# A change to a kernel

A Trainium2 kernel in raw Bass. Each change is traced through the code before it is run; then its result is given, and at the end why.

## The inputs

From the reference program:

~~~python
kernel_name = 'mk_cond_resid_d4_seqx_r8_5b4a4c'
~~~

The reference program's inputs, by name, type and shape:

~~~text
x: float32 [8, 128, 512]
itok_B_0_15: int32 [8]
itok_B_0_7: int32 [8]
itok_B_0_4: int32 [8]
itok_B_2_6: int32 [8]
L0_cond_weight: float32 [16, 512, 512]
L1_cond_W: float32 [512, 512]
L1_cond_Wr: float32 [8, 512]
L1_cond_A: float32 [8, 16, 512]
L1_cond_B: float32 [8, 512, 16]
L2_cond_weight: float32 [512, 512]
L2_cond_bias: float32 [512]
L2_cond_lora_A: float32 [5, 512, 32]
L2_cond_lora_B: float32 [512, 32]
L3_cond_W_gate: float32 [1376, 512]
L3_cond_W_up: float32 [1376, 512]
L3_cond_W_down: float32 [512, 1376]
L3_cond_A_gate: float32 [1, 16, 16, 512]
L3_cond_B_gate: float32 [1, 16, 1376, 16]
L3_cond_A_up: float32 [1, 16, 16, 512]
L3_cond_B_up: float32 [1, 16, 1376, 16]
L3_cond_A_down: float32 [1, 16, 16, 1376]
L3_cond_B_down: float32 [1, 16, 512, 16]
~~~

## The kernel

This version passes the check below. Parts that the changes do not touch are left out, as marked.

~~~python
from contextlib import ExitStack
import concourse.bass as bass
from concourse import mybir
F32 = mybir.dt.float32
F32R = mybir.dt.float32r
I32 = mybir.dt.int32
U32 = mybir.dt.uint32
ALU = mybir.AluOpType
ACT = mybir.ActivationFunctionType
P = 128
B, S, D = 8, 128, 512
C = D // P
T = B * S
H = 2
HB = B // H
HT = T // H
E, R = 8, 16
ER = E * R
TM1 = ER + E
R2 = 32
RG = 2 * R
FC = 11
LANG_BIAS = 5.0
SCALING1 = 2.0
SCALING = 0.5
BANK = 512
KC = C - 1
WARM_UP = 9
W0_RING = 3
ACT_RING = 8
PAIRS = FC // 2
STEPS = 2 * PAIRS + 1
A11, A12, A22, S1, S2, S3, S4 = range(7)
def bass_four_residual_layers(nc, xT, ids0, ids1, ids2, ids3, w0, w1, aw1, b1, w2, a2, b2, bias2,
                              wgu, agu, sel, bgu, wd, ad, bd, out):
    ctx = ExitStack()
    with ctx:
        base = (nc.sbuf_base + 31) // 32 * 32
        def at(name, off, shape, dt=F32):
            return nc.alloc_sbuf_tensor_at(name, [P, *shape], dt, offset=base + off)
        KB = 1024
        o_xf, o_xb, o_act = 0, 16 * KB, 48 * KB
# ... lines 43 to 46 left out
        o_wgu = 136 * KB
        o_raw = o_wgu + 16 * KB
        o_slot2 = o_raw + 16 * KB
        o_bst = o_slot2 + 8 * KB
        o_tp = o_bst + 8 * KB
        o_ad = o_tp + 8 * KB
# ... lines 53 to 85 left out
        part = [[at(f"part{g}_{k}", o_act + (72 + 8 * g + 2 * k) * KB, [HT]) for k in range(4)] for g in range(2)]
        act_f = at("act_f", o_act + 24 * KB, [FC, T])
        ad_raw = at("ad_raw", o_ad, [B, FC, R])
        td_st = at("td_st", o_act + 68 * KB, [T], F32R)
        td_sb = at("td_sb", o_wgu + 12 * KB, [H, S])
        td_sel = at("td_sel", o_ad + 10 * KB, [2, P])
        bd_raw = at("bd_raw", o_tp, [B // 2, D])
        bd_st = at("bd_st", o_bst, [B // 2, D], F32R)
        wd_raw = at("wd_raw", o_raw, [C, FC, P])
        wd_hl = at("wd_hl", o_xb, [FC, 2, C, P], F32R)
        act_hl = [at(f"act_hl{i}", off, [2, HT], F32R) for i, off in enumerate(
            [o_act + 12 * KB, o_act + 16 * KB, o_act + 20 * KB, o_wgu, o_wgu + 4 * KB, o_wgu + 8 * KB,
             o_act + 72 * KB, o_act + 76 * KB])]
        m = [o_misc]
        def own(name, shape, dt=F32):
            n = 4
            for k in shape:
                n *= k
            t = at(name, m[0], shape, dt)
            m[0] += (n + 31) // 32 * 32
            return t
# ... lines 107 to 112 left out
        lang_i = own("lang_i", [B], I32)
        lang_f = own("lang_f", [B])
        iota_e = own("iota_e", [E])
        w1_raw = at("w1_raw", m[0], [C, C, P])
        wc = [at("wc_up", o_wgu, [2, 7, 2, P], F32R), own("wc_gate", [2, 7, 2, P], F32R)]
        assert base + m[0] <= nc.sbuf_usable_end, (base + m[0], nc.sbuf_usable_end)
        m[0] = o_wgu + 15 * KB
        lang_bias = own("lang_bias", [B, E])
# ... lines 121 to 129 left out
        bank = [ctx.enter_context(nc.psum_tensor(f"bank{i}", [P, BANK], F32)) for i in range(8)]
        def sem(name):
            return ctx.enter_context(nc.semaphore(name))
# ... lines 133 to 142 left out
        wd_in = [sem(f"wd_in{o}") for o in range(C)]
# ... lines 144 to 147 left out
        td_sel_step, td_banks_zeroed = sem("td_sel_step"), sem("td_banks_zeroed")
# ... lines 149 to 154 left out
        c11_ready, c12_ready, c21_ready, c22_ready = (sem(n) for n in (
            "c11_ready", "c12_ready", "c21_ready", "c22_ready"))
        part_copied, c_added = [sem("gate_part_copied"), sem("up_part_copied")], sem("c_added")
        xt_formed, xt_hi, xt_lo = sem("xt_formed"), sem("xt_hi"), sem("xt_lo")
        s_formed, wc_hi, wc_lo = sem("s_formed"), sem("wc_hi"), sem("wc_lo")
        wd_hi, wd_lo = sem("wd_hi"), sem("wd_lo")
        td_tm, td_done, down_done = sem("td_tm"), sem("td_done"), sem("down_done")
        act_used = sem("act_used")
        w0_hi, y0_copied, x1_hi = sem("w0_hi"), sem("y0_copied"), sem("x1_hi")
        w12_hi, gap_exp, hg_hi = sem("w12_hi"), sem("gap_exp"), sem("hg_hi")
        x_hi, t2_hi, t3_copied, t3_hi = sem("x_hi"), sem("t2_hi"), sem("t3_copied"), sem("t3_hi")
        t3_sel_step = sem("t3_sel_step")
        sel_copied, t2_uv_hi, td_copied = sem("sel_copied"), sem("t2_uv_hi"), sem("td_copied")
        bgu_hi, silu_done, act_hi = sem("bgu_hi"), sem("silu_done"), sem("act_hi")
        bd_hi, td_hi = sem("bd_hi"), sem("td_hi")
        w0_lo, x1_sum, x1_lo = sem("w0_lo"), sem("x1_sum"), sem("x1_lo")
        ranks_summed = sem("ranks_summed")
        w12_lo, router_step, gap_ready, h_gated_ready = (sem(n) for n in (
            "w12_lo", "router_step", "gap_ready", "h_gated_ready"))
        hg_lo, x_sum, x_lo = sem("hg_lo"), sem("x_sum"), sem("x_lo")
        t2_lo, t3_lo = sem("t2_lo"), sem("t3_lo")
        t2_uv_lo, hi_lo_copied = sem("t2_uv_lo"), sem("hi_lo_copied")
        bgu_ready, act_mul, act_lo = sem("bgu_ready"), sem("act_mul"), sem("act_lo")
        bd_ready, td_lo, x3_sum = sem("bd_ready"), sem("td_lo"), sem("x3_sum")
        def w0_landed(b):
            return 16 * (b // W0_RING + (b % W0_RING > 0))
        def number(l, h, o):
            return 8 * (l - 1) + C * h + o
        def x_splits(l, h, o):
            return number(l, h, o) + 1 - (2 if (l, h) == (2, 1) else 0)
        def thin1_bank(h, j):
            return bank[4 + j if h == 0 else j]
        def by_batch(tokens):
            return tokens.rearrange("p (b s) -> p b s", s=S)
        def x_f_tokens(o, cols):
            return x_f[:, cols.start // S:cols.stop // S, o]
# ... lines 191 to 214 left out
        def td_block(h, par):
            rows = slice(64 * par, 64 * par + 64)
            dst = td_st[rows, h * HT:(h + 1) * HT].rearrange("p (q b s) -> p q b s", b=2, s=S)
            src = bank[6 + h][rows, 0:2 * S].rearrange("p (q s) -> p q s", s=S)
            return dst[:, :, par], src
        DOWN_PIECES = [(o, slice(h * HT, (h + 1) * HT)) for h in range(H) for o in range(C)][:-1]
        DOWN_PIECES += [(C - 1, slice(first, first + 2 * S)) for first in (T - 4 * S, T - 2 * S)]
        def down_bank(o, cols):
            last = o == C - 1 and cols.start == T - 2 * S
            return bank[0 if last else (o if cols.start < HT else 4 + o)][:, cols.start % HT:(cols.stop - 1) % HT + 1]
        def rows_of(n):
            if n == STEPS - 1:
                return (0, 0), (0, 1)
            return (n // 2 * 2 + 1, n % 2), (n // 2 * 2 + 2, n % 2)
        F_ORDER = [*range(1, FC), 0]
        def raw_slot(fc):
            return F_ORDER.index(fc) % 4
# ... lines 232 to 260 left out
            return [v.rearrange("p c (b s) -> p b c s", s=S) for v in xt_place(k)]
        def xt_place(k):
            return [xb[:, i, 0:2, HT:T] if k == 0 else xt[k - 1][:, i] for i in range(2)]
        def act_piece(i):
            return F_ORDER[i % FC], slice(i // FC * HT, (i // FC + 1) * HT)
        PIECES = H * FC
        C_PART = (0, 2, 3, 1)
        block = ctx.enter_context(nc.Block())
        @block.sync
        def _(sp):
# ... lines 271 to 347 left out
            for b in range(B):
                rows = slice(64 * (b % 2), 64 * (b % 2) + 64)
                sp.dma_start(bd_raw[rows, b // 2], bd[adapter3[b]]).then_inc(bd_in, 16)
            for i, (o, cols) in enumerate(DOWN_PIECES):
                sp.wait_ge(x3_sum, i + 1)
                sp.dma_start(out[o, :, cols].rearrange("p (b s) -> p b s", s=S), x_f_tokens(o, cols)).then_inc(out_sent, 16)
            sp.wait_ge(out_sent, 16 * len(DOWN_PIECES))
        @block.gpsimd
        def _(pool):
            pool.memset(ident[:], 0.0).then_inc(const_step, 1)
            pool.wait_ge(const_step, 1)
            pool.affine_select(out=ident[:], in_=ident[:], compare_op=ALU.not_equal, fill=1.0, base=0,
                               pattern=[[-1, P]], channel_multiplier=1).then_inc(ident_ready, 1)
            pool.iota(iota_e[:], [[1, E]], base=0, channel_multiplier=0,
                      allow_small_or_imprecise_dtypes=True).then_inc(iota_ready, 1)
            pool.wait_ge(l0_tr, B)
            pool.wait_ge(w12_lo, nth["a2"])
            pool.wait_ge(main_done, 8)
            pool.memset(t3_sel[:], 0.0).then_inc(t3_sel_step, 1)
            pool.wait_ge(t3_sel_step, 1)
            pool.wait_ge(sel_in, 16)
            for g in range(2):
                for j in range(HB):
                    rows = slice(32 * j, 32 * j + 32)
                    first = 64 * (j % 2)
                    pool.tensor_copy(t3_sel[rows, g, j // 2, first:first + 64],
                                     sel_raw[rows, g * P:g * P + 64]).then_inc(t3_sel_step, 1)
                pool.wait_ge(t3_sel_step, 1 + HB * (g + 1))
            pool.memset(td_sel[:], 0.0).then_inc(td_sel_step, 1)
            pool.wait_ge(td_sel_step, 1)
            for j in range(HB):
                rows = slice(32 * j, 32 * j + 32)
                first = 64 * (j % 2)
                pool.tensor_copy(td_sel[rows, j // 2, first:first + 64],
                                 sel_raw[rows, 3 * P:3 * P + 64]).then_inc(td_sel_step, 1)
            pool.wait_ge(td_sel_step, 1 + HB)
            pool.wait_ge(sel_copied, 1)
            pool.wait_ge(hi_lo_copied, 1)
            pool.memset(t3_st[:].bitcast(F32), 0.0).then_inc(t3_zeroed, 1)
            def form_s(n):
                for fc, _ in rows_of(n):
                    pool.wait_ge(wgu_in[raw_slot(fc)], 16 * raw_uses(fc))
                if n == 0:
                    pool.wait_ge(l2_tm, H)
                else:
                    pool.wait_ge(wc_lo, 3 * n - 1)
                (a11, a12), (a21, a22) = ((wgu_block(n, i, 0, 2), wgu_block(n, i, 2, C)) for i in range(2))
                pool.tensor_tensor(s_tmp[:, 0], a21, a22, ALU.add).then_inc(s_formed, 1)
                pool.tensor_tensor(s_tmp[:, 2], a11, a21, ALU.subtract).then_inc(s_formed, 1)
                pool.wait_ge(s_formed, 4 * n + 1)
                pool.tensor_tensor(s_tmp[:, 1], s_tmp[:, 0], a11, ALU.subtract).then_inc(s_formed, 1)
                pool.wait_ge(s_formed, 4 * n + 3)
                pool.tensor_tensor(s_tmp[:, 3], a12, s_tmp[:, 1], ALU.subtract).then_inc(s_formed, 1)
            for n in range(STEPS):
                form_s(n)
                if n == 2:
                    pool.wait_ge(t3_done, H)
                    pool.memset(td_st[:].bitcast(F32), 0.0).then_inc(td_zeroed, 1)
        @block.scalar
        def _(act):
            def high(dst, src):
                return act.activation(dst, src, ACT.Copy)
# ... lines 410 to 477 left out
            def wc_high(n, part_of):
                src, hi, _ = wc_views(n, part_of)
                if part_of == 0:
                    if n >= 2:
                        act.wait_ge(c21_ready, n - 1)
                    for fc, _ in rows_of(n):
                        act.wait_ge(wgu_in[raw_slot(fc)], 16 * raw_uses(fc))
                elif part_of == 1:
                    act.wait_ge(s_formed, 4 * (n + 1))
                high(hi, src).then_inc(wc_hi, 1)
            def bgu_high(n, i):
                raw, st = bgu_views(n, i)
                act.wait_ge(bgu_in[bgu_place(n // 2)], bgu_landed(n // 2))
                if n >= 2:
                    act.wait_ge(c22_ready, n - 1)
                elif i == 1:
                    act.wait_ge(main_done, 16)
                high(st, raw).then_inc(bgu_hi, 1)
# ... lines 496 to 525 left out
            def copy_part(n, k):
                done, b = ((p1_done, 0), (p5_done, 2), (p6_done, 0), (p7_done, 0))[k]
                act.wait_ge(done, n + 1)
                if n >= 2:
                    act.wait_ge(silu_done if n % 2 == 0 else act_mul, 4 * (n // 2))
                high(part[n % 2][k][:], bank[4 * (n % 2) + b][:]).then_inc(part_copied[n % 2], 1)
            def silu(p, k):
                i, h = c_place(k)
                fc = rows_of(2 * p)[i][0]
                act.wait_ge(c_added, 8 * p + k + 1)
                act.activation(act_f[:, fc, h * HT:(h + 1) * HT], part[0][C_PART[k]][:], ACT.Silu).then_inc(silu_done, 1)
            def act_high(i):
                f, cols = act_piece(i)
                if i >= ACT_RING:
                    act.wait_ge(act_used, i - ACT_RING + 1)
                high(act_hl[i % ACT_RING][:, 0], act_f[:, f, cols]).then_inc(act_hi, 1)
            def wd_high(f):
                if f == 0:
                    for o in range(C):
                        act.wait_ge(wd_in[o], 16)
                high(wd_hl[:, F_ORDER[f], 0], wd_raw[:, :, F_ORDER[f]]).then_inc(wd_hi, 1)
            def td_copy(h):
                act.wait_ge(td_tm, h + 1)
                high(td_sb[:, h], bank[4 + h][:, 0:S]).then_inc(td_copied, 1)
            def td_high(h):
                act.wait_ge(td_done, h + 1)
                act.wait_ge(td_zeroed, 1)
                for par in range(2):
                    dst, src = td_block(h, par)
                    high(dst, src).then_inc(td_hi, 1)
# ... lines 556 to 574 left out
            for k in (0, 1):
                silu(0, k)
            wc_high(2, 0)
            copy_part(1, 3)
            for k in (2, 3):
                silu(0, k)
            for part_of in (1, 2):
                wc_high(2, part_of)
            for i in range(2):
                bgu_high(2, i)
            for n in range(2, STEPS):
                p, g = divmod(n, 2)
                more = n + 1 < STEPS
# ... lines 588 to 590 left out
                if more:
                    wc_high(n + 1, 0)
                copy_part(n, 0)
                copy_part(n, 1)
                if more:
                    wc_high(n + 1, 1)
                copy_part(n, 2)
                if more:
                    wc_high(n + 1, 2)
                if not more:
# ... lines 601 to 606 left out
                    for i in range(2):
                        bgu_high(n + 1, i)
            silu(PAIRS, 1)
            act.wait_ge(c22_ready, STEPS)
            for i in range(5):
                wd_high(i)
                if i == 0:
                    act.wait_ge(act_mul, 2 * FC)
                act_high(i)
            for h in range(H):
                td_copy(h)
            for i in range(5, FC):
                wd_high(i)
                act_high(i)
                if i == 7:
                    for h in range(H):
                        td_high(h)
            act.wait_ge(bd_in, 16 * B)
            high(bd_st[:], bd_raw[:]).then_inc(bd_hi, 1)
            for i in range(FC, PIECES):
                act_high(i)
        @block.vector
        def _(dve):
            def low(dst, src, hi):
                return dve.tensor_tensor(dst, src, hi.bitcast(F32), ALU.subtract)
# ... lines 632 to 773 left out
            def low_rows(st, raw):
                return dve.scalar_tensor_tensor(out=st, in0=st.bitcast(F32), scalar=lo_rows16[:, 0:1], in1=raw,
                                                op0=ALU.mult, op1=ALU.add)
            def wc_low(n, part_of):
                src, hi, lo = wc_views(n, part_of)
                dve.wait_ge(wc_hi, 3 * n + part_of + 1)
                low(lo, src, hi).then_inc(wc_lo, 1)
            def bgu_low(n, i):
                raw, st = bgu_views(n, i)
                dve.wait_ge(bgu_hi, bgu_count(n, i))
                low_rows(st, raw).then_inc(bgu_ready, 1)
            def form_t(k):
                b11, b12, b21, b22 = (x_f[:, h * HB:(h + 1) * HB, 2 * d:2 * d + 2] for d in range(2) for h in range(H))
                if k == 0:
                    dve.wait_ge(x_sum, number(2, 1, 1) + 1)
                    ins = dve.tensor_tensor(tx[0][:], b12, b11, ALU.subtract)
                elif k == 1:
                    dve.wait_ge(x_sum, number(2, 1, 3) + 1)
                    dve.wait_ge(xt_formed, 1)
                    ins = dve.tensor_tensor(tx[1][:], b22, tx[0][:], ALU.subtract)
                elif k == 2:
                    ins = dve.tensor_tensor(tx[2][:], b22, b12, ALU.subtract)
                else:
                    dve.wait_ge(xt_formed, 2)
                    ins = dve.tensor_tensor(tx[3][:], b21, tx[1][:], ALU.subtract)
                ins.then_inc(xt_formed, 1)
            def xt_low(k):
                hi, lo = xt_views(k)
                dve.wait_ge(xt_hi, k + 1)
                low(lo, tx[k][:], hi).then_inc(xt_lo, 1)
# ... lines 804 to 833 left out
            def add_c(n, k):
                ready, b = ((c11_ready, 1), (c12_ready, 2), (c21_ready, 3), (c22_ready, 0))[k]
                dve.wait_ge(ready, n + 1)
                dve.wait_ge(part_copied[n % 2], parts(n, C_PART[k]))
                dst = part[n % 2][C_PART[k]]
                dve.tensor_tensor(dst[:], bank[4 * (n % 2) + b][:], dst[:], ALU.add).then_inc(c_added, 1)
            def act_product(p, k):
                i, h = c_place(k)
                dst = act_f[:, rows_of(2 * p)[i][0], h * HT:(h + 1) * HT]
                dve.wait_ge(silu_done, 4 * p + k + 1)
                dve.wait_ge(c_added, 8 * p + 4 + k + 1)
                dve.tensor_tensor(dst, part[1][C_PART[k]][:], dst, ALU.mult).then_inc(act_mul, 1)
            def odd_product(h):
                dst = act_f[:, 0, h * HT:(h + 1) * HT]
                dve.wait_ge(silu_done, 4 * PAIRS + h + 1)
                dve.wait_ge(c_added, 8 * PAIRS + 2 + h + 1)
                dve.tensor_tensor(dst, part[0][C_PART[2 + h]][:], dst, ALU.mult).then_inc(act_mul, 1)
            def act_low(i):
                f, cols = act_piece(i)
                dve.wait_ge(act_hi, i + 1)
                low(act_hl[i % ACT_RING][:, 1], act_f[:, f, cols], act_hl[i % ACT_RING][:, 0]).then_inc(act_lo, 1)
            def wd_low(f):
                dve.wait_ge(wd_hi, f + 1)
                fc = F_ORDER[f]
                low(wd_hl[:, fc, 1], wd_raw[:, :, fc], wd_hl[:, fc, 0]).then_inc(wd_lo, 1)
            def zero_td_bank(h):
                dve.wait_ge(c_added, 8 * PAIRS)
                dve.memset(bank[4 + h][:, 0:S], 0.0).then_inc(td_banks_zeroed, 1)
            def td_low(h):
                dve.wait_ge(td_hi, 2 * h + 2)
                for par in range(2):
                    dst, src = td_block(h, par)
                    dve.scalar_tensor_tensor(out=dst, in0=dst.bitcast(F32), scalar=hi_lo[64 * par:64 * par + 64, 0:1],
                                             in1=src, op0=ALU.mult, op1=ALU.add).then_inc(td_lo, 1)
            def x3_add(i):
                o, cols = DOWN_PIECES[i]
                dst = x_f_tokens(o, cols)
                dve.wait_ge(down_done, i + 1)
                dve.tensor_tensor(dst, by_batch(down_bank(o, cols)), dst, ALU.add).then_inc(x3_sum, 1)
            xt_low(1)
            form_t(2)
            form_t(3)
# ... lines 876 to 887 left out
            wc_low(2, 0)
            add_c(1, 0)
            act_product(0, 0)
            for part_of in (1, 2):
                wc_low(2, part_of)
            add_c(1, 1)
            act_product(0, 1)
            for i in range(2):
                bgu_low(2, i)
            for n in range(2, STEPS):
                p, g = divmod(n, 2)
                more = n + 1 < STEPS
# ... lines 900 to 912 left out
                if more:
                    for part_of in (1, 2):
                        wc_low(n + 1, part_of)
                add_c(n, 1)
                if g == 1:
                    act_product(p, 1)
                if more:
                    for i in range(2):
                        bgu_low(n + 1, i)
            for h in range(H):
                add_c(STEPS - 1, 2 + h)
                odd_product(h)
            for i in range(5):
                wd_low(i)
                act_low(i)
            for i in range(5, FC):
                wd_low(i)
                act_low(i)
                if i == 8:
                    for h in range(H):
                        td_low(h)
            dve.wait_ge(bd_hi, 1)
            low_rows(bd_st[:], bd_raw[:]).then_inc(bd_ready, 1)
            for i in range(FC, PIECES - C):
                act_low(i)
            for k in range(C):
                x3_add(k)
                act_low(PIECES - C + k)
            for k in range(C, len(DOWN_PIECES)):
                x3_add(k)
        @block.tensor
        def _(pe):
            def transposes(dst, srcs):
                for k, src in enumerate(srcs):
                    ins = pe.transpose(dst[:, k * P:(k + 1) * P], src, ident[:])
                return ins
# ... lines 949 to 995 left out
            def split_product(dst, w_hi, w_lo, x, h, start, stop, cols=None):
                if cols is None:
                    cols = slice(h * HT, (h + 1) * HT)
                pe.matmul(dst, w_hi, x[0][:, cols], start=start, stop=False)
                pe.matmul(dst, w_hi, x[1][:, cols], start=False, stop=False)
                return pe.matmul(dst, w_lo, x[0][:, cols], start=False, stop=stop)
# ... lines 1002 to 1207 left out
                                        act_f[:, fc, b * S:(b + 1) * S], start=(i == 0), stop=(i == FC - 1))
                    if i == FC - 1:
                        ins.then_inc(td_tm, 1)
            def down_main(i, first, end):
                f, tokens = act_piece(i)
                hl = act_hl[i % ACT_RING]
                for o, cols in DOWN_PIECES[first:end]:
                    here = slice(cols.start - tokens.start, cols.stop - tokens.start)
                    ins = split_product(down_bank(o, cols), wd_hl[:, f, 0, o], wd_hl[:, f, 1, o],
                                        (hl[:, 0], hl[:, 1]), None, i % FC == 0, False, here)
                return ins
            def down_lora(i):
                o, cols = DOWN_PIECES[i]
                for first in range(cols.start, cols.stop, 2 * S):
                    pair_cols = slice(first, first + 2 * S)
                    dst = down_bank(o, cols)[:, first - cols.start:first - cols.start + 2 * S]
                    ins = pe.matmul(dst, bd_st[:, first // (2 * S), o * P:(o + 1) * P],
                                    td_st[:, pair_cols], start=False, stop=(pair_cols.stop == cols.stop))
                ins.then_inc(down_done, 1)
            def spread_ranks(h):
                pe.wait_ge(td_copied, h + 1)
                for q in range(2):
                    ins = pe.matmul(bank[6 + h][:, q * S:(q + 1) * S], td_sel[:, q], td_sb[:, h], start=True,
                                    stop=True)
                ins.then_inc(td_done, 1)
            pe.wait_ge(ad_in, 16 * B)
            pe.wait_ge(td_banks_zeroed, H)
            for i in range(FC):
                down_ranks(i)
            for i in range(PIECES):
                h, f = divmod(i, FC)
                pe.wait_ge(act_lo, i + 1)
                if h == 0:
                    pe.wait_ge(wd_lo, f + 1)
                if i == FC:
                    pe.wait_ge(td_lo, 4)
                    pe.wait_ge(x3_sum, 1)
                first, end = (0, C) if h == 0 else (C, len(DOWN_PIECES))
                if f < FC - 1:
                    down_main(i, first, end).then_inc(act_used, 1)
                else:
                    for k in range(first, end):
                        ins = down_main(i, k, k + 1)
                        if k == end - 1:
                            ins.then_inc(act_used, 1)
                        if k == 0:
                            pe.wait_ge(bd_ready, 1)
                            pe.wait_ge(td_lo, 2)
                        down_lora(k)
                if i == 2:
                    pe.wait_ge(td_sel_step, 1 + HB)
                    for half in range(H):
                        spread_ranks(half)
def kernel(**inputs):
    import numpy as np
    import concourse.bacc as bacc
# ... lines 1264 to 1310 left out
    for name, v in arrays.items():
        v = np.ascontiguousarray(v)
        feed[f"in_{name}"] = v
        args.append(nc.dram_tensor(f"in_{name}", v.shape, mb.dt.from_np(v.dtype), kind="ExternalInput").ap())
    out = nc.dram_tensor("out_0", (C, P, T), mb.dt.float32, kind="ExternalOutput").ap()
# ... lines 1316 to 1319 left out
~~~

## The check

Each version is built for the chip and then run in the instruction-level simulator with its race detector on. The run must end, and the outputs must be finite and agree with the reference within bounds. A version can fail by a data race, a semaphore race, a deadlock, NaN or inf, wrong values, a read of memory that it has not written, or a refusal by the build. The simulator fills memory that was never written with NaN and refuses most reads of bytes that still belong to an earlier tile. The race detector takes semaphore waits and drains, with what follows from them, as order. Queue order serves between TensorE's matmuls and transposes, except in the row-tile case below; on another engine it does not order a compute instruction's write after an earlier compute instruction's read, whatever the distance. It also counts as data races, when nothing orders them, two engines on one PSUM bank and 32-partition quadrant, reads included; two matmuls from different row tiles of one tiling mode into one bank and quadrant; and two Pool instructions in which different Q7 cores both read or both write the same 16 partitions, the cores being counted from each operand's start partition. A wait on an engine's compute instruction covers its earlier compute instructions. Most reads of SBUF or PSUM bytes last written under another tensor's name are refused, padding included.

## Change 1, to the kernel above

~~~diff
--- before.py
+++ after.py
@@ -27,7 +27,6 @@
 KC = C - 1
 WARM_UP = 9
 W0_RING = 3
-ACT_RING = 8
 PAIRS = FC // 2
 STEPS = 2 * PAIRS + 1
 A11, A12, A22, S1, S2, S3, S4 = range(7)
@@ -87,15 +86,30 @@
         act_f = at("act_f", o_act + 24 * KB, [FC, T])
         ad_raw = at("ad_raw", o_ad, [B, FC, R])
         td_st = at("td_st", o_act + 68 * KB, [T], F32R)
-        td_sb = at("td_sb", o_wgu + 12 * KB, [H, S])
-        td_sel = at("td_sel", o_ad + 10 * KB, [2, P])
+        td_sb = at("td_sb", o_slot2 + 7 * KB, [H, S])
         bd_raw = at("bd_raw", o_tp, [B // 2, D])
         bd_st = at("bd_st", o_bst, [B // 2, D], F32R)
-        wd_raw = at("wd_raw", o_raw, [C, FC, P])
-        wd_hl = at("wd_hl", o_xb, [FC, 2, C, P], F32R)
-        act_hl = [at(f"act_hl{i}", off, [2, HT], F32R) for i, off in enumerate(
-            [o_act + 12 * KB, o_act + 16 * KB, o_act + 20 * KB, o_wgu, o_wgu + 4 * KB, o_wgu + 8 * KB,
-             o_act + 72 * KB, o_act + 76 * KB])]
+        wd_raw = at("wd_raw", o_raw + KB, [C, FC, P])
+        wd_lo = at("wd_lo", o_raw + KB, [C, FC, P], F32R)
+        act_lo = at("act_lo", o_act + 24 * KB, [FC, T], F32R)
+        b11_hl = at("b11_hl", o_act + 85 * KB, [2, PAIRS, HT], F32R)
+        a11_hi = at("a11_hi", o_act + 80 * KB, [2, PAIRS, P], F32R)
+        b21_hl = at("b21_hl", o_xb, [2, PAIRS, HT], F32R)
+        a12_hl = at("a12_hl", o_xb + 20 * KB, [2, 2, PAIRS, P], F32R)
+        t1_hi = at("t1_hi", o_xb + 30 * KB, [PAIRS, HT], F32R)
+        t2_f = at("t2_f", o_xb + 40 * KB, [PAIRS, HT])
+        t2_lo_r = at("t2_lo_r", o_xb + 40 * KB, [PAIRS, HT], F32R)
+        odd_hi = [at(f"odd_hi{h}", o_xb + (50 + 4 * h) * KB, [HT], F32R) for h in range(H)]
+        wd0_hi = at("wd0_hi", o_xb + 52 * KB, [C, P], F32R)
+        s1_f = at("s1_f", o_ad + 5 * KB + KB // 2, [2, PAIRS, P])
+        s1_lo = at("s1_lo", o_ad + 5 * KB + KB // 2, [2, PAIRS, P], F32R)
+        s1_hi = at("s1_hi", o_ad, [2, PAIRS, P], F32R)
+        b22_hi = at("b22_hi", o_act + 88 * KB, [PAIRS, HT], F32R)
+        s2_hi = at("s2_hi", o_act + 98 * KB, [2, PAIRS, P], F32R)
+        t3_hi_r = at("t3_hi_r", o_xb, [PAIRS, HT], F32R)
+        t4_hi = at("t4_hi", o_xb + 10 * KB, [PAIRS, HT], F32R)
+        s4_hi = at("s4_hi", o_xb + 20 * KB, [2, PAIRS, P], F32R)
+        s3_hi = at("s3_hi", o_xb + 25 * KB, [2, PAIRS, P], F32R)
         m = [o_misc]
         def own(name, shape, dt=F32):
             n = 4
@@ -113,7 +127,12 @@
         lang_i = own("lang_i", [B], I32)
         lang_f = own("lang_f", [B])
         iota_e = own("iota_e", [E])
+        td_sel = own("td_sel", [2, P])
         w1_raw = at("w1_raw", m[0], [C, C, P])
+        a11_lo = at("a11_lo", m[0], [2, PAIRS, P], F32R)
+        a22_hi = at("a22_hi", m[0], [2, PAIRS, P], F32R)
+        t2_hi_r = at("t2_hi_r", m[0] + 5 * KB, [PAIRS, HT], F32R)
+        assert base + m[0] + 15 * KB <= nc.sbuf_usable_end
         wc = [at("wc_up", o_wgu, [2, 7, 2, P], F32R), own("wc_gate", [2, 7, 2, P], F32R)]
         assert base + m[0] <= nc.sbuf_usable_end, (base + m[0], nc.sbuf_usable_end)
         m[0] = o_wgu + 15 * KB
@@ -157,15 +176,17 @@
         part_copied, c_added = [sem("gate_part_copied"), sem("up_part_copied")], sem("c_added")
         xt_formed, xt_hi, xt_lo = sem("xt_formed"), sem("xt_hi"), sem("xt_lo")
         s_formed, wc_hi, wc_lo = sem("s_formed"), sem("wc_hi"), sem("wc_lo")
-        wd_hi, wd_lo = sem("wd_hi"), sem("wd_lo")
+        dn_hi, dn_lo, dw_hi, dw_lo = sem("dn_hi"), sem("dn_lo"), sem("dw_hi"), sem("dw_lo")
+        d0_hi, d0_lo = sem("d0_hi"), sem("d0_lo")
+        dt_formed, ds_formed = sem("dt_formed"), sem("ds_formed")
+        dp_done, sum_copied, x_pre = sem("dp_done"), sem("sum_copied"), sem("x_pre")
         td_tm, td_done, down_done = sem("td_tm"), sem("td_done"), sem("down_done")
-        act_used = sem("act_used")
         w0_hi, y0_copied, x1_hi = sem("w0_hi"), sem("y0_copied"), sem("x1_hi")
         w12_hi, gap_exp, hg_hi = sem("w12_hi"), sem("gap_exp"), sem("hg_hi")
         x_hi, t2_hi, t3_copied, t3_hi = sem("x_hi"), sem("t2_hi"), sem("t3_copied"), sem("t3_hi")
         t3_sel_step = sem("t3_sel_step")
         sel_copied, t2_uv_hi, td_copied = sem("sel_copied"), sem("t2_uv_hi"), sem("td_copied")
-        bgu_hi, silu_done, act_hi = sem("bgu_hi"), sem("silu_done"), sem("act_hi")
+        bgu_hi, silu_done = sem("bgu_hi"), sem("silu_done")
         bd_hi, td_hi = sem("bd_hi"), sem("td_hi")
         w0_lo, x1_sum, x1_lo = sem("w0_lo"), sem("x1_sum"), sem("x1_lo")
         ranks_summed = sem("ranks_summed")
@@ -174,7 +195,7 @@
         hg_lo, x_sum, x_lo = sem("hg_lo"), sem("x_sum"), sem("x_lo")
         t2_lo, t3_lo = sem("t2_lo"), sem("t3_lo")
         t2_uv_lo, hi_lo_copied = sem("t2_uv_lo"), sem("hi_lo_copied")
-        bgu_ready, act_mul, act_lo = sem("bgu_ready"), sem("act_mul"), sem("act_lo")
+        bgu_ready, act_mul = sem("bgu_ready"), sem("act_mul")
         bd_ready, td_lo, x3_sum = sem("bd_ready"), sem("td_lo"), sem("x3_sum")
         def w0_landed(b):
             return 16 * (b // W0_RING + (b % W0_RING > 0))
@@ -215,13 +236,36 @@
         def td_block(h, par):
             rows = slice(64 * par, 64 * par + 64)
             dst = td_st[rows, h * HT:(h + 1) * HT].rearrange("p (q b s) -> p q b s", b=2, s=S)
-            src = bank[6 + h][rows, 0:2 * S].rearrange("p (q s) -> p q s", s=S)
+            src = bank[2 + h][rows, 0:2 * S].rearrange("p (q s) -> p q s", s=S)
             return dst[:, :, par], src
-        DOWN_PIECES = [(o, slice(h * HT, (h + 1) * HT)) for h in range(H) for o in range(C)][:-1]
-        DOWN_PIECES += [(C - 1, slice(first, first + 2 * S)) for first in (T - 4 * S, T - 2 * S)]
-        def down_bank(o, cols):
-            last = o == C - 1 and cols.start == T - 2 * S
-            return bank[0 if last else (o if cols.start < HT else 4 + o)][:, cols.start % HT:(cols.stop - 1) % HT + 1]
+        DOWN_PIECES = [(o, slice(h * HT, (h + 1) * HT)) for h in range(H) for o in range(C)]
+        PRE_ORDER = (0, 1, 6, 7, 4, 5, 2, 3)
+        def down_bank(i):
+            return bank[((0, 4), (2, 6))[i // C][i % C // 2] + i % 2]
+        def pair_act(tile, i, h):
+            return tile[:, 1:FC, h * HT:(h + 1) * HT].rearrange("p (k i) t -> p k i t", i=2)[:, :, i]
+        def pair_wd(tile, d, i):
+            return tile[:, 2 * d:2 * d + 2, 1:FC].rearrange("p o (k i) n -> p o k i n", i=2)[:, :, :, i]
+        def tokens_of(k):
+            b = {(i, h): (pair_act(act_f, i, h), pair_act(act_lo, i, h)) for i in range(2) for h in range(H)}
+            return ((b[0, 0][0], b11_hl[:, 0], b11_hl[:, 1]),
+                    (b[1, 0][0], b21_hl[:, 0], b21_hl[:, 1]),
+                    (b[0, 0][0], t1_hi[:], b[0, 0][1]),
+                    (t2_f[:], t2_hi_r[:], t2_lo_r[:]),
+                    (b[1, 1][0], b22_hi[:], b[1, 1][1]),
+                    (b[0, 1][0], t3_hi_r[:], b[0, 1][1]),
+                    (b[1, 0][0], t4_hi[:], b[1, 0][1]))[k]
+        def weights_of(k):
+            a = {(d, i): (pair_wd(wd_raw, d, i), pair_wd(wd_lo, d, i)) for d in range(2) for i in range(2)}
+            return ((a[0, 0][0], a11_hi[:], a11_lo[:]),
+                    (a[0, 1][0], a12_hl[:, 0], a12_hl[:, 1]),
+                    (s1_f[:], s1_hi[:], s1_lo[:]),
+                    (a[0, 0][0], s2_hi[:], a[0, 0][1]),
+                    (a[0, 1][0], s4_hi[:], a[0, 1][1]),
+                    (a[1, 0][0], s3_hi[:], a[1, 0][1]),
+                    (a[1, 1][0], a22_hi[:], a[1, 1][1]))[k]
+        def sum_place(k):
+            return part[k // 4][k % 4]
         def rows_of(n):
             if n == STEPS - 1:
                 return (0, 0), (0, 1)
@@ -261,9 +305,6 @@
             return [v.rearrange("p c (b s) -> p b c s", s=S) for v in xt_place(k)]
         def xt_place(k):
             return [xb[:, i, 0:2, HT:T] if k == 0 else xt[k - 1][:, i] for i in range(2)]
-        def act_piece(i):
-            return F_ORDER[i % FC], slice(i // FC * HT, (i // FC + 1) * HT)
-        PIECES = H * FC
         C_PART = (0, 2, 3, 1)
         block = ctx.enter_context(nc.Block())
         @block.sync
@@ -348,7 +389,8 @@
             for b in range(B):
                 rows = slice(64 * (b % 2), 64 * (b % 2) + 64)
                 sp.dma_start(bd_raw[rows, b // 2], bd[adapter3[b]]).then_inc(bd_in, 16)
-            for i, (o, cols) in enumerate(DOWN_PIECES):
+            for i in (0, 1, 2, 3, 4, 5, 6, 7):
+                o, cols = DOWN_PIECES[i]
                 sp.wait_ge(x3_sum, i + 1)
                 sp.dma_start(out[o, :, cols].rearrange("p (b s) -> p b s", s=S), x_f_tokens(o, cols)).then_inc(out_sent, 16)
             sp.wait_ge(out_sent, 16 * len(DOWN_PIECES))
@@ -403,6 +445,31 @@
                 if n == 2:
                     pool.wait_ge(t3_done, H)
                     pool.memset(td_st[:].bitcast(F32), 0.0).then_inc(td_zeroed, 1)
+            def down_sum(k, dst, a, b, op):
+                if k > 0:
+                    pool.wait_ge(ds_formed, PAIRS * k)
+                for p in range(PAIRS):
+                    pool.tensor_tensor(dst[:, :, p], a[:, :, p], b[:, :, p], op).then_inc(ds_formed, 1)
+            def x_add_pre(n):
+                o, cols = DOWN_PIECES[PRE_ORDER[n]]
+                pool.wait_ge(sum_copied, n + 1)
+                for q in range(2):
+                    dst = x_f_tokens(o, slice(cols.start + q * 2 * S, cols.start + (q + 1) * 2 * S))
+                    pool.tensor_tensor(dst, by_batch(sum_place(n)[:, q * 2 * S:(q + 1) * 2 * S]), dst,
+                                       ALU.add).then_inc(x_pre, 1)
+            a11, a12 = (pair_wd(wd_raw, 0, i) for i in range(2))
+            a21, a22 = (pair_wd(wd_raw, 1, i) for i in range(2))
+            for o in range(C):
+                pool.wait_ge(wd_in[o], 16)
+            pool.wait_ge(wc_lo, 3 * STEPS)
+            down_sum(0, s1_f, a21, a22, ALU.add)
+            down_sum(1, a21, a11, a21, ALU.subtract)
+            pool.wait_ge(dw_lo, 1)
+            down_sum(2, a11, s1_f, a11, ALU.subtract)
+            pool.wait_ge(dw_lo, 2)
+            down_sum(3, a12, a12, a11, ALU.subtract)
+            for n in range(len(PRE_ORDER)):
+                x_add_pre(n)
         @block.scalar
         def _(act):
             def high(dst, src):
@@ -534,16 +601,55 @@
                 fc = rows_of(2 * p)[i][0]
                 act.wait_ge(c_added, 8 * p + k + 1)
                 act.activation(act_f[:, fc, h * HT:(h + 1) * HT], part[0][C_PART[k]][:], ACT.Silu).then_inc(silu_done, 1)
-            def act_high(i):
-                f, cols = act_piece(i)
-                if i >= ACT_RING:
-                    act.wait_ge(act_used, i - ACT_RING + 1)
-                high(act_hl[i % ACT_RING][:, 0], act_f[:, f, cols]).then_inc(act_hi, 1)
-            def wd_high(f):
-                if f == 0:
+            def tokens_high(k):
+                src, hi, _ = tokens_of(k)
+                if k == 0:
+                    act.wait_ge(c22_ready, STEPS - 1)
+                    act.wait_ge(act_mul, 4 * PAIRS)
+                elif k == 1:
+                    act.wait_ge(c12_ready, STEPS)
+                elif k < 4:
+                    act.wait_ge(dt_formed, k - 1)
+                    act.wait_ge(c21_ready, STEPS)
+                elif k == 4:
+                    act.wait_ge(dp_done, 1)
+                else:
+                    act.wait_ge(dt_formed, 4 if k == 5 else 3)
+                    act.wait_ge(dp_done, 2)
+                high(hi, src).then_inc(dn_hi, 1)
+            def weights_high(k):
+                src, hi, _ = weights_of(k)
+                if k == 0:
                     for o in range(C):
                         act.wait_ge(wd_in[o], 16)
-                high(wd_hl[:, F_ORDER[f], 0], wd_raw[:, :, F_ORDER[f]]).then_inc(wd_hi, 1)
+                elif k == 2:
+                    act.wait_ge(ds_formed, PAIRS)
+                    act.wait_ge(td_tm, H)
+                elif k == 3:
+                    act.wait_ge(ds_formed, 3 * PAIRS)
+                    act.wait_ge(dp_done, 1)
+                elif k == 4:
+                    act.wait_ge(ds_formed, 4 * PAIRS)
+                    act.wait_ge(dp_done, 2)
+                elif k == 5:
+                    act.wait_ge(ds_formed, 2 * PAIRS)
+                    act.wait_ge(dp_done, 2)
+                elif k == 6:
+                    act.wait_ge(dp_done, 1)
+                high(hi, src).then_inc(dw_hi, 1)
+            def odd_act_high(h):
+                if h == 0:
+                    act.wait_ge(c21_ready, STEPS)
+                act.wait_ge(act_mul, 4 * PAIRS + h + 1)
+                high(odd_hi[h][:], act_f[:, 0, h * HT:(h + 1) * HT]).then_inc(d0_hi, 1)
+            def odd_wd_high():
+                high(wd0_hi[:], wd_raw[:, :, 0]).then_inc(d0_hi, 1)
+            def copy_sum(k):
+                act.wait_ge(dp_done, (1, 3, 4, 6)[k // 2])
+                if k == 0:
+                    act.wait_ge(act_mul, 2 * FC)
+                src = bank[(6, 2, 6, 6)[k // 2] + k % 2]
+                high(sum_place(k)[:], src[:]).then_inc(sum_copied, 1)
             def td_copy(h):
                 act.wait_ge(td_tm, h + 1)
                 high(td_sb[:, h], bank[4 + h][:, 0:S]).then_inc(td_copied, 1)
@@ -575,13 +681,13 @@
             for k in (0, 1):
                 silu(0, k)
             wc_high(2, 0)
+            for i in range(2):
+                bgu_high(2, i)
             copy_part(1, 3)
             for k in (2, 3):
                 silu(0, k)
             for part_of in (1, 2):
                 wc_high(2, part_of)
-            for i in range(2):
-                bgu_high(2, i)
             for n in range(2, STEPS):
                 p, g = divmod(n, 2)
                 more = n + 1 < STEPS
@@ -591,9 +697,13 @@
                 if more:
                     wc_high(n + 1, 0)
                 copy_part(n, 0)
+                if not more:
+                    tokens_high(0)
                 copy_part(n, 1)
                 if more:
                     wc_high(n + 1, 1)
+                else:
+                    weights_high(0)
                 copy_part(n, 2)
                 if more:
                     wc_high(n + 1, 2)
@@ -607,24 +717,35 @@
                     for i in range(2):
                         bgu_high(n + 1, i)
             silu(PAIRS, 1)
-            act.wait_ge(c22_ready, STEPS)
-            for i in range(5):
-                wd_high(i)
-                if i == 0:
-                    act.wait_ge(act_mul, 2 * FC)
-                act_high(i)
+            tokens_high(1)
+            weights_high(1)
             for h in range(H):
                 td_copy(h)
-            for i in range(5, FC):
-                wd_high(i)
-                act_high(i)
-                if i == 7:
-                    for h in range(H):
-                        td_high(h)
+            odd_act_high(0)
+            odd_wd_high()
+            weights_high(2)
+            for k in range(2):
+                copy_sum(k)
+            tokens_high(2)
+            for h in range(H):
+                td_high(h)
             act.wait_ge(bd_in, 16 * B)
             high(bd_st[:], bd_raw[:]).then_inc(bd_hi, 1)
-            for i in range(FC, PIECES):
-                act_high(i)
+            tokens_high(3)
+            weights_high(3)
+            tokens_high(4)
+            weights_high(4)
+            for k in range(2, 4):
+                copy_sum(k)
+            tokens_high(5)
+            weights_high(5)
+            tokens_high(6)
+            for k in range(4, 6):
+                copy_sum(k)
+            weights_high(6)
+            odd_act_high(1)
+            for k in range(6, 8):
+                copy_sum(k)
         @block.vector
         def _(dve):
             def low(dst, src, hi):
@@ -848,14 +969,51 @@
                 dve.wait_ge(silu_done, 4 * PAIRS + h + 1)
                 dve.wait_ge(c_added, 8 * PAIRS + 2 + h + 1)
                 dve.tensor_tensor(dst, part[0][C_PART[2 + h]][:], dst, ALU.mult).then_inc(act_mul, 1)
-            def act_low(i):
-                f, cols = act_piece(i)
-                dve.wait_ge(act_hi, i + 1)
-                low(act_hl[i % ACT_RING][:, 1], act_f[:, f, cols], act_hl[i % ACT_RING][:, 0]).then_inc(act_lo, 1)
-            def wd_low(f):
-                dve.wait_ge(wd_hi, f + 1)
-                fc = F_ORDER[f]
-                low(wd_hl[:, fc, 1], wd_raw[:, :, fc], wd_hl[:, fc, 0]).then_inc(wd_lo, 1)
+            def form_down_t(k):
+                b11, b12, b21, b22 = (pair_act(act_f, i, h) for i in range(2) for h in range(H))
+                if k == 0:
+                    dve.wait_ge(td_tm, H)
+                    dve.wait_ge(dn_lo, 1)
+                    ins = dve.tensor_tensor(b11, b12, b11, ALU.subtract)
+                elif k == 1:
+                    dve.wait_ge(c21_ready, STEPS)
+                    dve.wait_ge(dt_formed, 1)
+                    ins = dve.tensor_tensor(t2_f[:], b22, b11, ALU.subtract)
+                elif k == 2:
+                    dve.wait_ge(dn_lo, 2)
+                    dve.wait_ge(dt_formed, 2)
+                    ins = dve.tensor_tensor(b21, b21, t2_f[:], ALU.subtract)
+                else:
+                    dve.wait_ge(dt_formed, 3)
+                    ins = dve.tensor_tensor(b12, b22, b12, ALU.subtract)
+                ins.then_inc(dt_formed, 1)
+            def tokens_low(k):
+                src, hi, lo = tokens_of(k)
+                dve.wait_ge(dn_hi, k + 1)
+                if k == 2:
+                    dve.wait_ge(dt_formed, 2)
+                elif k == 3:
+                    dve.wait_ge(dt_formed, 3)
+                elif k == 4:
+                    dve.wait_ge(dt_formed, 4)
+                low(lo, src, hi).then_inc(dn_lo, 1)
+            def weights_low(k):
+                src, hi, lo = weights_of(k)
+                dve.wait_ge(dw_hi, k + 1)
+                if k == 0:
+                    dve.wait_ge(c21_ready, STEPS)
+                elif k == 2:
+                    dve.wait_ge(ds_formed, 3 * PAIRS)
+                elif k == 3:
+                    dve.wait_ge(ds_formed, 4 * PAIRS)
+                low(lo, src, hi).then_inc(dw_lo, 1)
+            def odd_act_low(h):
+                dve.wait_ge(td_tm, H)
+                dve.wait_ge(d0_hi, 1 + 2 * h)
+                low(act_lo[:, 0, h * HT:(h + 1) * HT], act_f[:, 0, h * HT:(h + 1) * HT], odd_hi[h][:]).then_inc(d0_lo, 1)
+            def odd_wd_low():
+                dve.wait_ge(d0_hi, 2)
+                low(wd_lo[:, :, 0], wd_raw[:, :, 0], wd0_hi[:]).then_inc(d0_lo, 1)
             def zero_td_bank(h):
                 dve.wait_ge(c_added, 8 * PAIRS)
                 dve.memset(bank[4 + h][:, 0:S], 0.0).then_inc(td_banks_zeroed, 1)
@@ -868,8 +1026,9 @@
             def x3_add(i):
                 o, cols = DOWN_PIECES[i]
                 dst = x_f_tokens(o, cols)
+                dve.wait_ge(x_pre, 2 * PRE_ORDER.index(i) + 2)
                 dve.wait_ge(down_done, i + 1)
-                dve.tensor_tensor(dst, by_batch(down_bank(o, cols)), dst, ALU.add).then_inc(x3_sum, 1)
+                dve.tensor_tensor(dst, by_batch(down_bank(i)[:]), dst, ALU.add).then_inc(x3_sum, 1)
             xt_low(1)
             form_t(2)
             form_t(3)
@@ -888,12 +1047,12 @@
             wc_low(2, 0)
             add_c(1, 0)
             act_product(0, 0)
+            for i in range(2):
+                bgu_low(2, i)
             for part_of in (1, 2):
                 wc_low(2, part_of)
             add_c(1, 1)
             act_product(0, 1)
-            for i in range(2):
-                bgu_low(2, i)
             for n in range(2, STEPS):
                 p, g = divmod(n, 2)
                 more = n + 1 < STEPS
@@ -913,6 +1072,8 @@
                 if more:
                     for part_of in (1, 2):
                         wc_low(n + 1, part_of)
+                else:
+                    tokens_low(0)
                 add_c(n, 1)
                 if g == 1:
                     act_product(p, 1)
@@ -922,24 +1083,34 @@
             for h in range(H):
                 add_c(STEPS - 1, 2 + h)
                 odd_product(h)
-            for i in range(5):
-                wd_low(i)
-                act_low(i)
-            for i in range(5, FC):
-                wd_low(i)
-                act_low(i)
-                if i == 8:
-                    for h in range(H):
-                        td_low(h)
+            weights_low(0)
+            tokens_low(1)
+            weights_low(1)
+            odd_act_low(0)
+            odd_wd_low()
+            form_down_t(0)
+            form_down_t(1)
+            weights_low(2)
+            tokens_low(2)
+            for h in range(H):
+                td_low(h)
+            form_down_t(2)
             dve.wait_ge(bd_hi, 1)
             low_rows(bd_st[:], bd_raw[:]).then_inc(bd_ready, 1)
-            for i in range(FC, PIECES - C):
-                act_low(i)
-            for k in range(C):
-                x3_add(k)
-                act_low(PIECES - C + k)
-            for k in range(C, len(DOWN_PIECES)):
-                x3_add(k)
+            tokens_low(3)
+            weights_low(3)
+            form_down_t(3)
+            tokens_low(4)
+            weights_low(4)
+            for i in range(2):
+                x3_add(i)
+            tokens_low(5)
+            weights_low(5)
+            tokens_low(6)
+            weights_low(6)
+            odd_act_low(1)
+            for i in range(2, len(DOWN_PIECES)):
+                x3_add(i)
         @block.tensor
         def _(pe):
             def transposes(dst, srcs):
@@ -1208,56 +1379,79 @@
                                         act_f[:, fc, b * S:(b + 1) * S], start=(i == 0), stop=(i == FC - 1))
                     if i == FC - 1:
                         ins.then_inc(td_tm, 1)
-            def down_main(i, first, end):
-                f, tokens = act_piece(i)
-                hl = act_hl[i % ACT_RING]
-                for o, cols in DOWN_PIECES[first:end]:
-                    here = slice(cols.start - tokens.start, cols.stop - tokens.start)
-                    ins = split_product(down_bank(o, cols), wd_hl[:, f, 0, o], wd_hl[:, f, 1, o],
-                                        (hl[:, 0], hl[:, 1]), None, i % FC == 0, False, here)
-                return ins
+            def down_product(k, banks, start):
+                _, t_hi, t_lo = tokens_of(k)
+                _, w_hi, w_lo = weights_of(k)
+                pe.wait_ge(dn_lo, k + 1)
+                pe.wait_ge(dw_lo, k + 1)
+                for d in range(2):
+                    dst = bank[banks + d]
+                    for p in range(PAIRS):
+                        pe.matmul(dst[:], w_hi[:, d, p], t_hi[:, p], start=(start and p == 0), stop=False,
+                                  skip_group_check=True)
+                        pe.matmul(dst[:], w_hi[:, d, p], t_lo[:, p], start=False, stop=False, skip_group_check=True)
+                        ins = pe.matmul(dst[:], w_lo[:, d, p], t_hi[:, p], start=False, stop=(p == PAIRS - 1),
+                                        skip_group_check=True)
+                ins.then_inc(dp_done, 1)
+            def odd_chunk(i, start):
+                o, h = i % C, i // C
+                x_hi, x_lo = odd_hi[h][:], act_lo[:, 0, h * HT:(h + 1) * HT]
+                dst = down_bank(i)
+                pe.matmul(dst[:], wd0_hi[:, o], x_hi, start=start, stop=False, skip_group_check=True)
+                pe.matmul(dst[:], wd0_hi[:, o], x_lo, start=False, stop=False, skip_group_check=True)
+                pe.matmul(dst[:], wd_lo[:, o, 0], x_hi, start=False, stop=True, skip_group_check=True)
             def down_lora(i):
                 o, cols = DOWN_PIECES[i]
                 for first in range(cols.start, cols.stop, 2 * S):
                     pair_cols = slice(first, first + 2 * S)
-                    dst = down_bank(o, cols)[:, first - cols.start:first - cols.start + 2 * S]
+                    dst = down_bank(i)[:, first - cols.start:first - cols.start + 2 * S]
                     ins = pe.matmul(dst, bd_st[:, first // (2 * S), o * P:(o + 1) * P],
-                                    td_st[:, pair_cols], start=False, stop=(pair_cols.stop == cols.stop))
+                                    td_st[:, pair_cols], start=False, stop=(pair_cols.stop == cols.stop),
+                                    skip_group_check=True)
                 ins.then_inc(down_done, 1)
             def spread_ranks(h):
                 pe.wait_ge(td_copied, h + 1)
                 for q in range(2):
-                    ins = pe.matmul(bank[6 + h][:, q * S:(q + 1) * S], td_sel[:, q], td_sb[:, h], start=True,
+                    ins = pe.matmul(bank[2 + h][:, q * S:(q + 1) * S], td_sel[:, q], td_sb[:, h], start=True,
                                     stop=True)
                 ins.then_inc(td_done, 1)
             pe.wait_ge(ad_in, 16 * B)
             pe.wait_ge(td_banks_zeroed, H)
             for i in range(FC):
                 down_ranks(i)
-            for i in range(PIECES):
-                h, f = divmod(i, FC)
-                pe.wait_ge(act_lo, i + 1)
-                if h == 0:
-                    pe.wait_ge(wd_lo, f + 1)
-                if i == FC:
-                    pe.wait_ge(td_lo, 4)
-                    pe.wait_ge(x3_sum, 1)
-                first, end = (0, C) if h == 0 else (C, len(DOWN_PIECES))
-                if f < FC - 1:
-                    down_main(i, first, end).then_inc(act_used, 1)
-                else:
-                    for k in range(first, end):
-                        ins = down_main(i, k, k + 1)
-                        if k == end - 1:
-                            ins.then_inc(act_used, 1)
-                        if k == 0:
-                            pe.wait_ge(bd_ready, 1)
-                            pe.wait_ge(td_lo, 2)
-                        down_lora(k)
-                if i == 2:
-                    pe.wait_ge(td_sel_step, 1 + HB)
-                    for half in range(H):
-                        spread_ranks(half)
+            down_product(0, 6, True)
+            pe.wait_ge(td_sel_step, 1 + HB)
+            pe.wait_ge(c_added, 4 * STEPS)
+            for h in range(H):
+                spread_ranks(h)
+            down_product(1, 0, True)
+            pe.wait_ge(d0_lo, 2)
+            for i in range(2):
+                odd_chunk(i, False)
+            for i in range(2, C):
+                odd_chunk(i, True)
+            pe.wait_ge(td_lo, 4)
+            down_product(2, 2, True)
+            pe.wait_ge(bd_ready, 1)
+            for i in range(2):
+                down_lora(i)
+            pe.wait_ge(sum_copied, 2)
+            down_product(3, 6, False)
+            pe.wait_ge(sum_copied, 4)
+            down_product(4, 2, False)
+            pe.wait_ge(sum_copied, 6)
+            down_product(5, 6, False)
+            down_product(6, 4, False)
+            for i in range(2, C):
+                down_lora(i)
+            pe.wait_ge(d0_lo, 3)
+            for i in range(C, C + 2):
+                odd_chunk(i, False)
+                down_lora(i)
+            pe.wait_ge(sum_copied, 8)
+            for i in range(C + 2, 2 * C):
+                odd_chunk(i, False)
+                down_lora(i)
 def kernel(**inputs):
     import numpy as np
     import concourse.bacc as bacc
~~~

### Trace

**Step 1. The diff in order.**
- Constants: `ACT_RING` is dropped.
- Buffers: `td_sb` and `td_sel` move, `wd_raw` shifts by 1 KB, and in-place `wd_lo`/`act_lo` plus operand tiles for seven products are added.
- `a11_lo` and `a22_hi` lie at `m[0]`, under `wc_gate`, and `t2_hi_r` at `m[0] + 5 * KB`.
- Semaphores: `dn_*`, `dw_*`, `d0_*`, `dt_formed`, `ds_formed`, `dp_done`, `sum_copied`, `x_pre` replace `act_hi`, `act_used`, `wd_hi` and others.
- Helpers: `td_block` reads banks 2 and 3; `down_bank` is rewritten; `tokens_of`, `weights_of`, `sum_place` are new.
- SP: output loop over eight pieces.
- Pool: four weight sums, then eight adds into `x_f`.
- ACT, DVE: `bgu_high(2, i)`/`bgu_low(2, i)` move earlier; new split and copy sequences.
- PE: seven products, odd chunks, LoRA.

**Step 2. Is the algebra right?** S1=A21+A22, S2=S1−A11, S3=A11−A21, S4=A12−S2. T1=B12−B11, T2=B22−T1, T3=B22−B12, and b21 becomes B21−T2.
- Banks 0,1: P1=A12·B21, plus copied P0=A11·B11, gives C11, pieces 0,1.
- Banks 6,7: P0, then P0+S2T2 (U2), then +S3T3 (U3).
- Banks 2,3: S1T1, then +S4B22; with copied U2 this is C12, pieces 4,5.
- Banks 4,5: A22(B21−T2), with copied U3, is C21, pieces 2,3.
- Banks 6,7 hold U3; copied S1T1 completes C22, pieces 6,7.

`PRE_ORDER = (0, 1, 6, 7, 4, 5, 2, 3)` names exactly these targets for P0, S1T1, U2, U3. The signs agree.

**Step 3. PSUM copies against PE.** `copy_sum` waits `(1, 3, 4, 6)[k // 2]` and reads banks (6,2,6,6)+k%2. `dp_done` 1, 3, 4, 6 follow products 0, 2, 3, 5, into banks 6, 2, 6, 6. PE adds again only after `sum_copied` 2 (product 3), 4 (product 4), 6 (product 5), 8 (odd chunks 6,7). Product 6 writes banks 4,5 meanwhile. No bank meets two engines.

**Step 4. Accumulation bits.** Products 0, 1, 2 start with `start=True` at p=0 in each bank. Odd chunks 2,3 start banks 4,5, and product 6 then adds. Spread ranks use banks 2,3 before product 2, whose start follows `pe.wait_ge(td_lo, 4)`. Old contents of banks 4,5 were read by `td_copy`, awaited in `spread_ranks` through `td_copied`. The Trainium skill's PSUM page says a start clears bits for the whole bank and the quadrants written, and no open group is cut.

**Step 5. Earlier bank readers.** Product 0 takes banks 6,7 after step 9. `tokens_high(0)` waits `act_mul` 20, and the products behind it waited for step 9's `c_added`; `dn_lo` 1 carries that to PE. Banks 0 to 3 are taken after `c_added` 44 = 4·11. Closed.

**Step 6. In-place weights.** Pool waits `ds_formed` 5k between sums, so the read of a21 in sum 0 precedes its overwrite. Sum 2 overwrites a11 after `dw_lo` 1; sum 3 overwrites a12 after `dw_lo` 2. `weights_low(2)` overwrites `s1_f` after `ds_formed` 15, when sum 2 has read it. `weights_low(3)` overwrites S2 after 20, when sum 3 has read it. PE reads the low values as `wd_lo`, `s1_lo`, the names they were written under.

**Step 7. In-place tokens.** `form_down_t(0)` overwrites b11 after `td_tm` H and `dn_lo` 1. T2 is read by form 2 before `tokens_low(3)` overwrites it (`dt_formed` 3). b22 is read by form 3 before `tokens_low(4)` (`dt_formed` 4). T1's low part waits `dt_formed` 2. Each DVE overwrite after a DVE read has a semaphore wait.

**Step 8. Overlaps in bytes.** `b11_hl` is 2·5·512·4 = 20 KB at o_act+85, ending o_act+105 = o_raw+1 KB, exactly where `wd_raw` starts. `wd_raw` is 22 KB, ending o_raw+23, where `td_sb` takes 1 KB up to o_bst. `s1_f` starts 5632 B into o_ad, the end of `ad_raw` (8·11·16·4). `s1_hi` covers `ad_raw` after `td_tm` H. `odd_hi[1]` ends at o_xb+56 = o_act+24, the start of `act_f`.

**Step 9. Does `b11_hl` or `a11_hi` hit live data?** They cover part[1] and `wc_up`. `tokens_high(0)` waits `c22_ready` 10 and `act_mul` 20, so step 9 is over. Which `wc` tile step 10 uses is in left-out `wc_views`; the names suggest odd steps use `wc_up`. `lang_bias` and its neighbours at o_wgu+15 KB are also covered; lines 121-129 are left out. `a11_lo` under `wc_gate` waits `c21_ready` 11, the same semaphore that lets `wc_high` reuse a tile.

**Step 10. Reuse among new tiles.** part[1] takes `copy_sum` 4 to 7 after `dp_done` 4; `a11_hi` and `b11_hl` died at 1. `b22_hi`, `s2_hi`, `a22_hi` wait 1. `t3_hi_r`, `t4_hi`, `s3_hi`, `s4_hi` wait 2, past product 1. `copy_sum(0)` waits `act_mul` 22, so part[0] has been consumed.

**Step 11. The removed `c22_ready` STEPS wait.** Which wait now protects `bd_st`? `td_copy` waits `td_tm`, raised by PE after its last step, so every earlier PE read is covered. `tokens_high(1)` keeps `c12_ready` 11 for o_xb, and o_act tiles keep `c21_ready`; the last PE reader of `xb` is in left-out lines.

**Step 12. Deadlock.** ACT's `copy_sum(0)` needs product 0, hence `dn_lo` 1 and `dw_lo` 1, both issued earlier on DVE. `td_high` needs `spread_ranks`, after `td_copy`. `copy_sum(2)` needs product 2: `d0_lo` 2, `td_lo` 4, `dw_lo` 3, whose ACT parts come earlier. DVE's `x3_add(0)` needs `x_pre` 2 and `down_done` 1, after product 2. `copy_sum(6)` needs product 5; `tokens_low(5)` and `weights_low(5)` need only earlier ACT work. `x3_add(2)` needs `x_pre` 14, from `sum_copied` 7. The moved `bgu_high(2)` needs `c22_ready` 1, which `silu(0, 3)` already needs indirectly through `c_added` 4; its DMA order is left out.

**Step 13. `x_f` and output.** Pool adds two halves per piece, and `x3_add` waits `2 * PRE_ORDER.index(i) + 2`: 2, 4, 14, 16, 10, 12, 6, 8. DVE then adds, and SP sends at `x3_sum` i+1 in the same order. Pool touches only SBUF, so its GPSIMD restriction on PSUM is kept. Views have three free dims at most.

**Step 14. Weighing.** No printed line gives a fault. The riskiest access is `b11_hl`, written over `wc_up` while step 10 runs, closed by `act.wait_ge(c22_ready, STEPS - 1)` as far as printed. The unseen scratch at o_wgu+15 KB, the added kilobyte of `wd_raw`, and the total behind the new assert remain small risks. The forecast is a pass.

Verdict before the run: it passes the check (chance of passing: 77 in 100).

### Result

The version passed the check. It also gave the right result on a Trainium2 chip.

## Why change 1 passed

A near version failed with a data race:

~~~text
RaceCondition: Single-core race (core 0)
WRITE(s1_lo_125) without proper synchronization with prior op READ(s1_f_124) which is Pool instruction #79, but this WRITE is only synchronized with Pool instructions through #73.
Prior Instruction I-973 :  PL TensorTensor wait:S[ds_formed]>=10 out=[dt.float32@wd_raw_111_set+128:[[5632, 128], [1408, 2], [1, 128]]] in=[dt.float32@s1_f_124_set:[[1280, 128], [640, 2], [1, 128]], dt.float32@wd_raw_111_set+128:[[5632, 128], [1408, 2], [1, 128]]] op=AluOpType.subtract  update:S[ds_formed]++1
[cut]
~~~

From that version to this one:

~~~diff
--- before.py
+++ after.py
@@ -1003,4 +1003,8 @@
                 if k == 0:
                     dve.wait_ge(c21_ready, STEPS)
+                elif k == 2:
+                    dve.wait_ge(ds_formed, 3 * PAIRS)
+                elif k == 3:
+                    dve.wait_ge(ds_formed, 4 * PAIRS)
                 low(lo, src, hi).then_inc(dw_lo, 1)
             def odd_act_low(h):
~~~

It passes. The place that broke in the near version is `s1_lo`, laid on the bytes of `s1_f`. DVE writes it in `weights_low(2)`, and Pool reads `s1_f` in `down_sum(2, a11, s1_f, a11, ALU.subtract)`. The ACT split that DVE waits for, `weights_high(2)`, waits for Pool's sums only by `act.wait_ge(ds_formed, PAIRS)`, which covers sum 0 alone. What keeps it right is `dve.wait_ge(ds_formed, 3 * PAIRS)`, that is 15, when all five parts of sum 2 have finished.

The near version lacked the branches for `k == 2` and `k == 3`. Its message names `WRITE(s1_lo_125)` against `READ(s1_f_124)` by Pool #79, which waits `S[ds_formed]>=10`: the first part of sum 2. DVE was ordered only through #73, the last part of sum 0, as the wait for 5 gives.

The `k == 3` branch does the same for S2: sum 3 reads it in `a11` before `wd_lo` overwrites it, hence 20. Its absence alone is not run.

The deciding rule comes from the code and the message: an in-place overwrite on another engine needs a wait reaching the last reader. The Trainium skill agrees that engines meet only through semaphores.

The trace in hindsight. The forecast was right. Step 6 decided it: sum 2 reads `s1_f`, and the waits for 15 and 20 hold the overwrites back; both recount. One step is false. Step 11 says "`o_act` tiles keep `c21_ready`"; `b11_hl` and `a11_hi` are written after `c22_ready` 10 and `act_mul` 20, `b22_hi` and `s2_hi` after `dp_done` 1, while `c21_ready` 11 guards `t1_hi`, `t2_hi_r`, `odd_hi` and `a11_lo`. Step 14 ranked `b11_hl` riskiest, though the near failure lay in step 6's access. Steps 9, 11 and 12 rested partly on left-out lines: `wc_views`, the scratch at `o_wgu + 15 * KB`, the last reader of `xb`, the DMA order. The pass settles those doubts and the space assert, for the checker; the chip run gave the right result.

To carry over. Where a low part is written in place over a source that another engine also reads for later sums, check that the writer's wait reaches the count of the last such read, not merely that of the source's formation.
